# A change to a kernel

A Trainium2 kernel in raw Bass. Each change is traced through the code before it is run; then its result is given, and at the end why.

## The inputs

The reference program's inputs, by name, type and shape:

~~~text
x: float32 [4, 256, 128]
ctx_1024: float32 [4, 1601, 128]
L0_attn_w_attn: float32 [384, 128]
L0_attn_b_attn: float32 [384]
L0_attn_w_proj: float32 [128, 128]
L0_attn_b_proj: float32 [128]
L0_xattn_Wq: float32 [128, 128]
L0_xattn_bq: float32 [128]
L0_xattn_Wk: float32 [128, 128]
L0_xattn_bk: float32 [128]
L0_xattn_Wv: float32 [128, 128]
L0_xattn_bv: float32 [128]
L0_xattn_Wo: float32 [128, 128]
L0_xattn_bo: float32 [128]
L0_ffn_router_w: float32 [128, 8]
L0_ffn_router_b: float32 [8]
L0_ffn_routed_w1: float32 [8, 128, 64]
L0_ffn_routed_w3: float32 [8, 128, 64]
L0_ffn_routed_w2: float32 [8, 64, 128]
L0_ffn_shared_w1: float32 [2, 128, 64]
L0_ffn_shared_w3: float32 [2, 128, 64]
L0_ffn_shared_w2: float32 [2, 64, 128]
~~~

## The kernel

This version passes the check below. Parts that the changes do not touch are left out, as marked.

~~~python
from contextlib import ExitStack
import numpy as np
import concourse.bass as bass
from concourse import mybir
F32 = mybir.dt.float32
BF16 = mybir.dt.bfloat16
ALU = mybir.AluOpType
ACT = mybir.ActivationFunctionType
AX = mybir.AxisListType
B, T, C, S = 4, 256, 128, 1601
H = 16
D = C // H
P = 128
NT = T // P
NC = -(-S // P)
LAST = S - (NC - 1) * P
G = 4
HG = H // G
NP = H // 2
E_RT, E_SH, HID = 8, 2, 64
NB = (E_RT + E_SH) * HID // P
NB_RT = E_RT * HID // P
KEEP = 50
ROUNDS = 7
DUMMY = ROUNDS * 8 - KEEP
TOP = 2
GDUMMY = 8 - TOP
SCALE = float(1.0 / np.sqrt(np.float32(D)))
EPS = 1e-5
BIG = 1.0e30
TAKEN = -3.0e38
TAKEN_BELOW = -2.0e38
PARTS = 6
HEAD_ROWS = PARTS * D
QK_ROWS = 2 * HEAD_ROWS
VH = D + 1
VROW = H * VH
ALL_ROWS = QK_ROWS + 2
W_QKV, W_PROJ, W_XQ, W_XK, W_XV, W_XO = 0, 3 * C, 4 * C, 5 * C, 6 * C, 7 * C
W_R = 8 * C
W_1 = W_R + E_RT
W_3 = W_1 + NB * P
W_2 = W_3 + NB * P
W_ALL = W_2 + NB * P
B_Q, B_XQ, B_K, B_XK = range(4)
R_V, R_PROJ, R_XV, R_XO, R_R = 0, C, 2 * C, 3 * C, 4 * C
R_ALL = 4 * C + E_RT
PIECES = [(0, 401), (401, 400), (801, 400), (1201, 400)]
KBANKS = [(0, 512), (512, 512), (1024, 512), (1536, S - 1536)]
VGROUPS = [range(0, 4), range(4, 8), range(8, 12), range(12, 13)]
class Stage:
    def __init__(self, sem, per):
        self.sem, self.per = sem, per
    def now(self, b, n=None):
        return b * self.per + (self.per if n is None else n)
    def last(self, b, n=None):
        return (b - 1) * self.per + (self.per if n is None else n)
def wait_past(eng, sem, value):
    if value > 0:
        eng.wait_ge(sem, value)
class Slots:
    def __init__(self, filled, emptied, jobs, unsignalled=()):
        self.n = len(filled)
        self.jobs = jobs
        self.index = {job: i for i, job in enumerate(jobs)}
        self.filled_sems, self.emptied_sems = filled, emptied
        assert len(self.index) == len(jobs)
        self.fills, count = {}, [0] * self.n
        for i, (step, b) in enumerate(jobs):
            count[i % self.n] += step[0] not in unsignalled
            self.fills[step, b] = count[i % self.n]
    def at(self, job, b):
        return self.index[job, b] % self.n
    def use(self, job, b):
        return self.index[job, b] // self.n + 1
    def filled(self, job, b):
        return self.filled_sems[self.at(job, b)]
    def emptied(self, job, b):
        return self.emptied_sems[self.at(job, b)]
    def wait_filled(self, eng, job, b):
        eng.wait_ge(self.filled(job, b), self.fills[job, b])
    def wait_emptied(self, eng, job, b):
        eng.wait_ge(self.emptied(job, b), self.use(job, b))
    def wait_free(self, eng, job, b):
        wait_past(eng, self.emptied(job, b), self.use(job, b) - 1)
def build(nc, x, ctxT, w_all, col_bias, row_bias, out):
    with ExitStack() as ctx:
        def sb(name, shape, dt=F32):
            return ctx.enter_context(nc.sbuf_tensor(name, shape, dt))
        def ps(name, shape):
            return ctx.enter_context(nc.psum_tensor(name, shape, F32))
        def sem(name):
            return ctx.enter_context(nc.semaphore(name))
# ... lines 94 to 113 left out
        xnT = sb("xnT", [P, 3, T])
        qk = [sb("qk", [P, 2, T]), sb("q2", [P, 1, T])]
        qk_part = [sb("qk_part", [P, 3, 2, T], BF16), sb("q2_part", [P, 3, 1, T], BF16)]
        Qs = sb("Qs", [P, NP, 2, T], BF16)
        Ks = sb("Ks", [P, NP, T], BF16)
        Vs = sb("Vs", [P, NT * VROW + 32 - VH])
        S0 = sb("S0", [P, NT, T])
        nff = sb("nff", [P, NT, T + DUMMY])
        top = sb("top", [P, 2, NT, T + DUMMY])
        top8 = sb("top8", [P, NT, 8])
        bias = sb("bias", [P, NT, T])
        biasT = sb("biasT", [P, 3 * P])
        junk = sb("junk", [P, 2, NT, T])
        ones = junk[:].bitcast(BF16).rearrange("p i t n -> p (i t n)")[0:2, 0:S]
        smax = sb("smax", [P, NT, H])
        sm_neg = sb("sm_neg", [H, T])
        sm_part = sb("sm_part", [H, 2, T], BF16)
        biased = sb("biased", [P, 2, HG * T])
        probs = sb("probs", [P, 4, HG * T])
        yT = {k: sb(k + "yT", [P, G, T]) for k in "sx"}
        rden = {k: sb(k + "rden", [P, NT, H]) for k in "sx"}
        yrow = {k: sb(k + "yrow", [P, NT, C]) for k in "sx"}
        ycT = {k: sb(k + "ycT", [P, T]) for k in "sx"}
        x1 = sb("x1", [P, NT, C])
        x1b = sb("x1b", [P, 2, NT, C])
        kf = sb("kf", [P, S])
        k_part = sb("k_part", [P, 3, S], BF16)
        Kx = sb("Kx", [P, NP, S], BF16)
        Qx = [sb(f"Qx{i}", [P, NP, 2, T], BF16) for i in range(2)]
        Vx = sb("Vx", [P, 2, NC * VROW + 32 - VH])
        xmax4 = sb("xmax4", [P, 2, NT, HG, 4])
        xmax = sb("xmax", [P, 2, NT, HG])
        xm_neg = sb("xm_neg", [HG, T])
        xm_part = sb("xm_part", [HG, 2, 2, T], BF16)
        x2 = sb("x2", [P, NT, C])
        logits = sb("logits", [P, NT, E_RT + GDUMMY])
        ranked = sb("ranked", [P, NT, E_RT + GDUMMY])
        best8 = sb("best8", [P, NT, 8])
        neg_best = sb("neg_best", [P, NT, 1])
        eg = sb("eg", [P, NT, E_RT])
        egm = sb("egm", [P, NT, E_RT])
        gates = sb("gates", [P, NT, E_RT])
        gsum = sb("gsum", [P, NT, 1])
        grec = sb("grec", [P, NT, 1])
        gatesT = sb("gatesT", [E_RT, T])
        en = sb("en", [P, 2, T])
        sg = sb("sg", [P, 2, T])
        h13 = sb("h13", [P, 2, 2, T])
        hT = sb("hT", [P, NB, T])
        xout = sb("xout", [P, NT, C])
        scr_q = nc.dram_tensor("scr_q", (H, D, 6, T), BF16, kind="Internal").ap()
        scr_q2 = nc.dram_tensor("scr_q2", (H, D, 6, T), BF16, kind="Internal").ap()
        scr_k = nc.dram_tensor("scr_k", (H, D, 6, T), BF16, kind="Internal").ap()
        scr_xk = [nc.dram_tensor(f"scr_xk{b}", (H, D, 6, S), BF16, kind="Internal").ap() for b in range(B)]
        p_sc = [ps(f"p_sc{i}", [P, 2, 512]) for i in range(2)]
        p_pv = ps("p_pv", [P, 512])
        p_r = [ps(f"p_r{i}", [P, 512]) for i in range(3)]
        N = G * NC
        prep = [(0, "load"), (1, ("stats", 0)), (2, ("norm", 0)), (3, "xn1T"), (5, "qk"), (15, "v"), (20, "xb")]
        prep += [(6 + i, ("split", 0, i)) for i in range(4)] + [(6 + n, ("k", n)) for n in range(4)]
        prep += [(10, "qk_write"), (12, "qk_read")] + [(10 + 3 * i, ("k_split", i)) for i in range(4)]
        prep += [(14, "score0"), (15, "ff")] + [(16 + r, ("top", r)) for r in range(ROUNDS)]
        prep += [(23, "drop"), (24, "bias"), (25, "biasT")]
        prep += [(26 + h // 2, ("smax", h)) for h in range(H)] + [(34, "smT"), (35, "sm_split"), (36, "sm_send")]
        prep += [(41 + 2 * g, ("ssum", g)) for g in range(G)]
        prep += [(38 + i, ("sscore", i)) for i in range(G * NT)] + [(39 + i, ("sexp", i)) for i in range(G * NT)]
        prep += [(22, "k_write")]
        prep += [(49 + t, ("sy", t)) for t in range(NT)] + [(51, "sycT"), (52, "sproj"), (53, ("stats", 1)),
                                                            (54, ("norm", 1)), (55, "xn2T"), (56, "q2")]
        prep += [(57 + i, ("split", 1, i)) for i in range(4)] + [(61, "q2_write"), (62, "q2_read")]
        tail = [(3 + t, ("xy", t)) for t in range(NT)] + [(5, "xycT"), (6, "xproj"), (7, ("stats", 2)),
                                                          (8, ("norm", 2)), (9, "xn3T"), (11, "router"), (12, "gate1"),
                                                          (13, "gate2"), (14, "gate3"), (15, "gatesT")]
        tail += [(16 + 2 * n, ("h13", n)) for n in range(NB)] + [(17 + 2 * n, ("en1", n)) for n in range(NB)]
        tail += [(18 + 2 * n, ("h", n)) for n in range(NB)] + [(21 + 2 * n, ("gate", n)) for n in range(NB_RT)]
        tail += [(28, "ffn"), (29, "store")]
        pieces = [("xmax", g, t, j, n) for g in range(G) for t in range(NT) for j in range(HG)
                  for n in range(len(PIECES))]
        PG = len(pieces) // G
        LEAD, TURN = PG + 10, 3
        FIRST = -(-LEAD * N // len(pieces)) + 64
        EARLY = 12
        events = []
        for b in range(B):
            t0 = N * b
            start = t0 - FIRST - (EARLY if b else 0)
            events += [(start + t, 1, step, b) for t, step in prep]
            events += [(start + (11 if b < 2 else 48) + n, 1, ("vx", n), b) for n in range(len(VGROUPS))]
            for g in range(G):
                t = t0 - N + NC * (g + 1) + 1 if b else start + 30
                events.append((t, 1, ("kx_read", g), b))
                events.append((t0 + NC * (g + 1) + 1, 1, ("keep", g), b))
            for i in range(N):
                g, c = divmod(i, NC)
                events.append((t0 + i, 1.2, ("score", g, c), b))
                events.append((t0 + i + 1, 3, ("sum", g, c), b))
            for m, piece in enumerate(pieces):
                at = lambda m: t0 + (m - LEAD) * N / len(pieces)
                events.append((int(at(m) // 1), 2, piece, b))
                if (m + 1) % PG == 0:
                    g = piece[1]
                    events.append((int(at(m) // 1), 2, ("xmax8", g), b))
                    events.append((int(at(m + TURN) // 1), 2.5, ("xmT", g), b))
            events += [(t0 + N + t, 1, step, b) for t, step in tail]
        events.sort(key=lambda e: (e[0], e[1]))
        order = [(step, b) for _, _, step, b in events]
        in_ring = {"xn1T", "xn2T", "xn3T", "qk", "v", "k", "vx", "score0", "ff", "biasT", "smax", "smT", "ssum", "sy",
                   "sycT", "sproj", "q2", "xmax", "xmT", "xy", "xycT", "xproj", "router", "gatesT", "h13", "gate", "ffn"}
        def kind(step):
            return step if isinstance(step, str) else step[0]
        ring_jobs = [(step, b) for step, b in order if kind(step) in in_ring]
        score_jobs = [(step, b) for step, b in order if kind(step) in ("sscore", "score")]
        exp_jobs = [(step, b) for step, b in order if kind(step) in ("sexp", "score")]
        stages = []
        def stage(name, per):
            stages.append(Stage(sem(name), per))
            return stages[-1]
        def slots(name, n, jobs, unsignalled=()):
            return Slots([sem(f"{name}_filled{i}") for i in range(n)], [sem(f"{name}_emptied{i}") for i in range(n)], jobs,
                         unsignalled)
        ring = slots("ring", 3, ring_jobs, unsignalled=("ssum",))
        sc = slots("scores", 2, score_jobs)
        pr = slots("probs", 4, exp_jobs)
        scores_added = stage("scores_added", G * NT)
        def wait_scores_taken(eng, job, b):
            i = sc.index[job, b] - sc.n
            if i >= 0:
                before, bb = score_jobs[i]
                if before[0] == "sscore":
                    eng.wait_ge(scores_added.sem, scores_added.now(bb, before[1] + 1))
                else:
                    pr.wait_filled(eng, before, bb)
        sums_kept = stage("sums_kept", G)
        w_in, rows_set, const_step, consts, colbs_ready, ones_set, ones_in = sem("w_in"), sem("rows_set"), sem("const_step"), sem("consts"), sem("colbs_ready"), sem("ones_set"), sem("ones_in")
        x_in, ctx_in = stage("x_in", 16), stage("ctx_in", 16)
        ln_step = [stage(f"ln{k}_step", 4) for k in range(3)]
        xn_ready = [stage(f"xn{k}_ready", 2) for k in range(3)]
        var_ready = [stage(f"var{k}_ready", 1) for k in range(3)]
        rstd_ready = [stage(f"rstd{k}_ready", 1) for k in range(3)]
        part_step = [stage("qk_part_step", 3), stage("q2_part_step", 3)]
        part_ready = [stage("qk_part_ready", 1), stage("q2_part_ready", 1)]
        sqk_written, sqk_packed = stage("sqk_written", 96), stage("sqk_packed", 48)
        q2_written, q2_packed = stage("q2_written", 48), stage("q2_packed", 32)
        top_step = stage("top_step", 4 * ROUNDS)
        drop_ready, bias_ready = stage("drop_ready", 1), stage("bias_ready", 1)
        smax_first = stage("smax_first", H)
        sm_step, sm_ready, sm_packed = stage("sm_step", 1), stage("sm_ready", 1), stage("sm_packed", 32)
        rden_ready = {k: stage(k + "rden_ready", NT) for k in "sx"}
        xb_ready, x1b_ready = stage("xb_ready", 1), stage("x1b_ready", 1)
        kpart_step, kpart_ready = stage("kpart_step", 3), stage("kpart_ready", 1)
        xk_written = stage("xk_written", 48)
        xk_packed = [stage(f"xk_packed{g}", 16) for g in range(G)]
        xmax_ready = stage("xmax_ready", G)
        xm_step, xm_ready = stage("xm_step", G), stage("xm_ready", G)
        xm_packed = [stage(f"xm_packed{g}", 32) for g in range(G)]
        gate_step, eg_ready, gates_ready = stage("gate_step", 8), stage("eg_ready", 2), stage("gates_ready", 1)
        en_ready, en1_ready = stage("en_ready", NB), stage("en1_ready", NB)
        h_step, h_ready = stage("h_step", 2 * NB), stage("h_ready", NB)
        stored = stage("stored", 16)
        block = ctx.enter_context(nc.Block())
        @block.sync
        def _(sp):
            sp.dma_start(w[:], w_all).then_inc(w_in, 16)
            sp.dma_start(colb[:], col_bias).then_inc(w_in, 16)
            sp.dma_start(rowb[:], row_bias.to_broadcast([P, R_ALL])).then_inc(w_in, 16)
            sp.wait_ge(ones_set, 1)
            for keys, n in ((Ks, T), (Kx, S)):
                sp.dma_start(keys[QK_ROWS:ALL_ROWS], ones[0:2, 0:n].unsqueeze(1).to_broadcast([2, NP, n])).then_inc(ones_in, 16)
            sp.wait_ge(rows_set, 1)
            def to_scratch(scratch, src, repeat, done):
                dst = scratch.rearrange("h d c n -> (h d) c n")
                n = src.shape[-1]
                for k, (c0, width) in enumerate(((0, 3), (3, 2), (5, 1))):
                    part = src[:, k:k + 1, :].to_broadcast([P, width, n]) if repeat else src[:, 0:width, :]
                    sp.dma_start(dst[:, c0:c0 + width, :], part).then_inc(done.sem, 16)
            def keys_from_scratch(dst, scratch, p0, p1, done):
                src = scratch.rearrange("(p s) d c n -> (s d c) p n", s=2)
                sp.dma_start(dst[0:QK_ROWS, p0:p1, :], src[:, p0:p1, :]).then_inc(done.sem, 16)
            def queries_from_scratch(dst, scratch, done):
                src = scratch.rearrange("(p s) d c n -> s (d c) p n", s=2)
                for s in range(2):
                    sp.dma_start(dst[s * HEAD_ROWS:(s + 1) * HEAD_ROWS, :, s, :], src[s]).then_inc(done.sem, 16)
            def max_rows(dst, part, p0, p1, done):
                for r in range(2):
                    row = dst[QK_ROWS + r:QK_ROWS + r + 1, p0:p1].rearrange("o p s n -> o (p s) n")
                    sp.dma_start(row, part[:, r, :]).then_inc(done.sem, 16)
            for step, b in order:
                if step == "load":
                    wait_past(sp, xn_ready[0].sem, xn_ready[0].last(b))
                    wait_past(sp, xb_ready.sem, xb_ready.last(b))
                    sp.dma_start(xin[:], x[b].rearrange("(t p) c -> p t c", p=P)).then_inc(x_in.sem, 16)
                    if b:
                        ring.wait_filled(sp, ("vx", 3), b - 1)
                    sp.dma_start(ctx_sb[:], ctxT[b]).then_inc(ctx_in.sem, 16)
                elif step == "qk_write":
                    sp.wait_ge(part_ready[0].sem, part_ready[0].now(b))
                    to_scratch(scr_q, qk_part[0][:, :, 0, :], True, sqk_written)
                    to_scratch(scr_k, qk_part[0][:, :, 1, :], False, sqk_written)
                elif step == "qk_read":
                    sp.wait_ge(sqk_written.sem, sqk_written.now(b))
                    queries_from_scratch(Qs, scr_q, sqk_packed)
                    keys_from_scratch(Ks, scr_k, 0, NP, sqk_packed)
                elif step == "k_write":
                    sp.wait_ge(kpart_ready.sem, kpart_ready.now(b))
                    to_scratch(scr_xk[b], k_part[:], False, xk_written)
                elif step[0] == "kx_read":
                    g = step[1]
                    sp.wait_ge(xk_written.sem, xk_written.now(b))
                    if b:
                        sc.wait_filled(sp, ("score", g, NC - 1), b - 1)
                    keys_from_scratch(Kx, scr_xk[b], 2 * g, 2 * g + 2, xk_packed[g])
                elif step == "sm_send":
                    sp.wait_ge(sm_ready.sem, sm_ready.now(b))
                    max_rows(Qs, sm_part, 0, NP, sm_packed)
                elif step == "q2_write":
                    sp.wait_ge(part_ready[1].sem, part_ready[1].now(b))
                    to_scratch(scr_q2, qk_part[1][:, :, 0, :], True, q2_written)
                elif step == "q2_read":
                    sp.wait_ge(q2_written.sem, q2_written.now(b))
                    sp.wait_ge(rows_set, 3)
                    if b > 1:
                        sc.wait_filled(sp, ("score", G - 1, NC - 1), b - 2)
                    queries_from_scratch(Qx[b % 2], scr_q2, q2_packed)
                elif step[0] == "xmT":
                    g = step[1]
                    sp.wait_ge(xm_ready.sem, xm_ready.now(b, g + 1))
                    max_rows(Qx[b % 2], xm_part[:, g % 2], 2 * g, 2 * g + 2, xm_packed[g])
                elif step == "store":
                    ring.wait_emptied(sp, "ffn", b)
                    sp.dma_start(out[b].rearrange("(t p) c -> p t c", p=P), xout[:]).then_inc(stored.sem, 16)
            sp.wait_ge(stored.sem, stored.now(B - 1))
        @block.gpsimd
        def _(pool):
            count = [0]
            def step(ins):
                count[0] += 1
                ins.then_inc(const_step, 1)
                pool.wait_ge(const_step, count[0])
            nc.gpsimd.memset(ident[:], 0.0)
            nc.gpsimd.memset(neg_before[:], -1.0)
# ... lines 354 to 362 left out
            step(nc.gpsimd.memset(Vx[:], 0.0))
            nc.gpsimd.memset(Vs[:, 0:NT * VROW].rearrange("p (h d) -> p h d", d=VH)[:, :, D:VH], 1.0)
            for i in range(2):
                nc.gpsimd.memset(Vx[:, i, 0:NC * VROW].rearrange("p (h d) -> p h d", d=VH)[:, :, D:VH], 1.0)
            nc.gpsimd.affine_select(out=ident[:], in_=ident[:], compare_op=ALU.not_equal, fill=1.0, base=0,
                                    pattern=[[-1, P]], channel_multiplier=1)
            nc.gpsimd.affine_select(out=neg_before[:], in_=neg_before[:], compare_op=ALU.is_gt, fill=0.0, base=0,
                                    pattern=[[1, P]], channel_multiplier=-1)
            nc.gpsimd.affine_select(out=acausal[:], in_=acausal[:], compare_op=ALU.is_ge, fill=-BIG, base=0,
                                    pattern=[[P, NT], [-1, T]], channel_multiplier=1)
            nc.gpsimd.affine_select(out=off_diag[:], in_=off_diag[:], compare_op=ALU.not_equal, fill=0.0, base=0,
                                    pattern=[[P, NT], [-1, T]], channel_multiplier=1)
            step(nc.gpsimd.affine_select(out=earlier[:], in_=earlier[:], compare_op=ALU.is_gt, fill=0.0, base=0,
                                         pattern=[[P, NT], [-1, T]], channel_multiplier=1))
            nc.gpsimd.memset(earlier[:, :, 0:1], 0.0)
            step(nc.gpsimd.affine_select(out=expert_rows[:], in_=expert_rows[:], compare_op=ALU.is_ge, fill=0.0,
                                         base=0, pattern=[[P, NB_RT], [1, P]], channel_multiplier=-HID))
            nc.gpsimd.affine_select(out=expert_rows[:], in_=expert_rows[:], compare_op=ALU.is_ge, fill=0.0,
                                    base=HID - 1, pattern=[[-P, NB_RT], [-1, P]],
                                    channel_multiplier=HID).then_inc(consts, 1)
            pool.wait_ge(w_in, 48)
            def row(r0):
                return rowb[:, r0:r0 + C].unsqueeze(1).to_broadcast([P, NT, C])
            for step, b in order:
                if step[0] == "stats":
                    k = step[1]
                    pool.wait_ge(ln_step[k].sem, ln_step[k].now(b))
                    nc.gpsimd.tensor_scalar(var_eps[:, k], mv[:, k, :, 1:2], EPS, None, ALU.add).then_inc(var_ready[k].sem, 1)
                    pool.wait_ge(var_ready[k].sem, var_ready[k].now(b))
                    nc.gpsimd.tensor_tensor(rstd[:, k], var_eps[:, k], minus_half[:], ALU.pow).then_inc(rstd_ready[k].sem, 1)
                elif step == "xb":
                    pool.wait_ge(x_in.sem, x_in.now(b))
                    if b:
                        ring.wait_emptied(pool, "sproj", b - 1)
                    nc.gpsimd.tensor_tensor(xb[:], xin[:], row(R_PROJ), ALU.add).then_inc(xb_ready.sem, 1)
                elif step[0] == "k_split":
                    i = step[1]
                    if i in (1, 3):
                        pool.wait_ge(kpart_step.sem, kpart_step.now(b, i))
                    if i == 1:
                        nc.gpsimd.tensor_tensor(kf[:], kf[:], k_part[:, 0, :], ALU.subtract).then_inc(kpart_step.sem, 1)
                    elif i == 3:
                        nc.gpsimd.tensor_tensor(k_part[:, 2, :], kf[:], k_part[:, 1, :],
                                                ALU.subtract).then_inc(kpart_ready.sem, 1)
                elif step == "sm_split":
                    ring.wait_emptied(pool, "smT", b)
                    nc.gpsimd.tensor_copy(sm_part[:, 0, :], sm_neg[:]).then_inc(sm_step.sem, 1)
                    pool.wait_ge(sm_step.sem, sm_step.now(b))
                    nc.gpsimd.tensor_tensor(sm_part[:, 1, :], sm_neg[:], sm_part[:, 0, :],
                                            ALU.subtract).then_inc(sm_ready.sem, 1)
                elif step == "q2":
                    ring.wait_emptied(pool, "sproj", b)
                    if b > 1:
                        ring.wait_emptied(pool, "xproj", b - 2)
                    nc.gpsimd.tensor_tensor(x1b[:, b % 2], x1[:], row(R_XO), ALU.add).then_inc(x1b_ready.sem, 1)
                elif step[0] == "xmT":
                    g = step[1]
                    ring.wait_emptied(pool, step, b)
                    if g >= 2:
                        pool.wait_ge(xm_packed[g - 2].sem, xm_packed[g - 2].now(b))
                    elif b:
                        pool.wait_ge(xm_packed[G - 2 + g].sem, xm_packed[G - 2 + g].last(b))
                    nc.gpsimd.tensor_copy(xm_part[:, g % 2, 0, :], xm_neg[:]).then_inc(xm_step.sem, 1)
                    pool.wait_ge(xm_step.sem, xm_step.now(b, g + 1))
                    nc.gpsimd.tensor_tensor(xm_part[:, g % 2, 1, :], xm_neg[:], xm_part[:, g % 2, 0, :],
                                            ALU.subtract).then_inc(xm_ready.sem, 1)
                elif step[0] == "en1":
                    n = step[1]
                    pool.wait_ge(en_ready.sem, en_ready.now(b, n + 1))
                    nc.gpsimd.tensor_scalar(en[:, n % 2], en[:, n % 2], 1.0, None, ALU.add).then_inc(en1_ready.sem, 1)
                elif step[0] == "h":
                    n = step[1]
                    k = n % 2
                    pool.wait_ge(h_step.sem, h_step.now(b, 2 * n + 1))
                    ring.wait_emptied(pool, ("h13", n), b)
                    nc.gpsimd.tensor_tensor(sg[:, k, :], h13[:, k, 0, :], sg[:, k, :], ALU.mult).then_inc(h_step.sem, 1)
                    pool.wait_ge(h_step.sem, h_step.now(b, 2 * n + 2))
                    nc.gpsimd.tensor_tensor(sg[:, k, :] if n < NB_RT else hT[:, n, :], h13[:, k, 1, :], sg[:, k, :],
                                            ALU.mult).then_inc(h_ready.sem, 1)
        @block.tensor
        def _(pe):
            pe.wait_ge(w_in, 48)
            pe.wait_ge(consts, 1)
            def turn(job, src, b):
                ring.wait_free(pe, job, b)
                for t in range(NT):
                    last = pe.transpose(p_r[ring.at(job, b)][0:src.shape[2], t * P:(t + 1) * P], src[:, t, :], ident[:])
                last.then_inc(ring.filled(job, b), 1)
            def sums(out_ps, V, probs_at, rows, g, k, lo, width, first, last_k):
                for j in range(HG):
                    v0 = k * VROW + (HG * g + j) * VH
                    mm = pe.matmul(out_ps[32 * j:32 * j + 32, lo:lo + width], V[0:rows, v0:v0 + 32],
                                   probs[0:rows, probs_at, j * width:(j + 1) * width], start=first, stop=last_k,
                                   skip_group_check=True)
                return mm
            for step, b in order:
                name = kind(step)
                o = p_r[ring.at(step, b)] if name in in_ring else None
                if name == "xn1T":
                    pe.wait_ge(xn_ready[0].sem, xn_ready[0].now(b))
                    turn(step, xn[:, 0], b)
                elif name == "qk":
                    ring.wait_emptied(pe, "xn1T", b)
                    ring.wait_free(pe, step, b)
                    for i in range(2):
                        mm = pe.matmul(o[:, i * T:(i + 1) * T], w[:, W_QKV + i * C:W_QKV + (i + 1) * C], xnT[:, 0],
                                       start=True, stop=True)
                    mm.then_inc(ring.filled(step, b), 1)
                elif name == "v":
                    ring.wait_free(pe, step, b)
                    for t in range(NT):
                        mm = pe.matmul(o[:, t * C:(t + 1) * C], xnT[:, 0, t * P:(t + 1) * P],
                                       w[:, W_QKV + 2 * C:W_QKV + 3 * C], start=True, stop=True)
                    mm.then_inc(ring.filled(step, b), 1)
                elif name == "k":
                    k0, width = KBANKS[step[1]]
                    pe.wait_ge(ctx_in.sem, ctx_in.now(b))
                    ring.wait_free(pe, step, b)
                    pe.matmul(o[:, 0:width], w[:, W_XK:W_XK + C], ctx_sb[:, k0:k0 + width],
                              start=True, stop=True).then_inc(ring.filled(step, b), 1)
                elif name == "vx":
                    ring.wait_free(pe, step, b)
                    for i, c in enumerate(VGROUPS[step[1]]):
                        rows = min(P, S - c * P)
                        mm = pe.matmul(o[0:rows, i * C:(i + 1) * C], ctx_sb[:, c * P:c * P + rows],
                                       w[:, W_XV:W_XV + C], start=True, stop=True)
                    mm.then_inc(ring.filled(step, b), 1)
                elif name == "score0":
                    pe.wait_ge(sqk_packed.sem, sqk_packed.now(b))
                    ring.wait_free(pe, step, b)
                    for t in range(NT):
                        mm = pe.matmul(o[:, t * T:(t + 1) * T], Qs[0:QK_ROWS, 0, 0, t * P:(t + 1) * P],
                                       Ks[0:QK_ROWS, 0, :], start=True, stop=True)
                    mm.then_inc(ring.filled(step, b), 1)
                elif name == "ff":
                    ring.wait_emptied(pe, "score0", b)
                    ring.wait_free(pe, step, b)
                    pe.matmul(o[:, 0:T], neg_before[:], S0[:, 0, :], start=True, stop=True)
                    pe.matmul(o[:, T:2 * T], neg_ones[:], S0[:, 0, :], start=True, stop=False)
                    pe.matmul(o[:, T:2 * T], neg_before[:], S0[:, 1, :], start=False,
                              stop=True).then_inc(ring.filled(step, b), 1)
                elif name == "biasT":
                    pe.wait_ge(bias_ready.sem, bias_ready.now(b))
                    ring.wait_free(pe, step, b)
                    pe.transpose(o[:, 0:P], bias[:, 0, 0:P], ident[:])
                    pe.transpose(o[:, P:2 * P], bias[:, 1, 0:P], ident[:])
                    pe.transpose(o[:, 2 * P:3 * P], bias[:, 1, P:T], ident[:]).then_inc(ring.filled(step, b), 1)
                elif name == "smax":
                    h = step[1]
                    ring.wait_free(pe, step, b)
# ... lines 513 to 619 left out
                elif name == "gatesT":
                    pe.wait_ge(gates_ready.sem, gates_ready.now(b))
                    turn(step, gates, b)
                elif name == "h13":
                    n = step[1]
                    ring.wait_free(pe, step, b)
# ... lines 626 to 635 left out
                elif name == "ffn":
                    for n in range(NB_RT):
                        ring.wait_emptied(pe, ("gate", n), b)
                    pe.wait_ge(h_ready.sem, h_ready.now(b))
                    ring.wait_free(pe, step, b)
                    for t in range(NT):
                        for n in range(NB):
                            mm = pe.matmul(o[:, t * C:(t + 1) * C], hT[:, n, t * P:(t + 1) * P],
                                           w[:, W_2 + n * P:W_2 + (n + 1) * P], start=(n == 0), stop=(n == NB - 1))
                    mm.then_inc(ring.filled(step, b), 1)
        @block.scalar
        def _(act):
            act.wait_ge(w_in, 48)
            act.wait_ge(colbs_ready, 1)
            def evacuate(dst, job, width, b, parts=P, **kw):
                ring.wait_filled(act, job, b)
                nc.scalar.activation(dst, p_r[ring.at(job, b)][0:parts, 0:width], kw.pop("func", ACT.Copy), **kw).then_inc(
                    ring.emptied(job, b), 1)
            for step, b in order:
# ... lines 655 to 716 left out
                elif name == "gatesT":
                    evacuate(gatesT[:], step, T, b, parts=E_RT)
                elif name == "h13":
                    n = step[1]
                    ring.wait_filled(act, step, b)
                    if n >= 2:
                        act.wait_ge(en1_ready.sem, en1_ready.now(b, n - 1))
                        act.wait_ge(h_ready.sem, h_ready.now(b, n - 1))
                    o = p_r[ring.at(step, b)]
                    nc.scalar.activation(en[:, n % 2, :], o[:, 0:T], ACT.Exp, scale=-1.0).then_inc(en_ready.sem, 1)
                    nc.scalar.activation(h13[:, n % 2].rearrange("p i n -> p (i n)"), o[:],
                                         ACT.Copy).then_inc(ring.emptied(step, b), 1)
        @block.vector
        def _(dve):
# ... lines 731 to 735 left out
            def heads_from(ps, r0, rows, m):
                return (ps[0:rows, 0:m * C].rearrange("p (t h d) -> p t h d", t=m, d=D),
                        rowb[0:rows, r0:r0 + C].rearrange("p (h d) -> p h d", d=D).unsqueeze(1).to_broadcast([rows, m, H, D]))
            for step, b in order:
# ... lines 740 to 850 left out
                        ring.wait_emptied(dve, "biasT", b)
                    if i >= 2:
                        pr.wait_filled(dve, ("sexp", i - 2), b)
                    elif b:
                        pr.wait_filled(dve, ("sexp", G * NT - 2 + i), b - 1)
                    four = [P, 2, 2, width]
                    nc.vector.tensor_tensor(biased[:, i % 2, 0:HG * width].rearrange("p (s q n) -> p s q n", s=2, q=2),
                                            p_sc[sc.at(step, b)][:, :, 0:2 * width].rearrange("p s (q n) -> p s q n", q=2),
                                            biasT[:, k * T:k * T + width].unsqueeze(1).unsqueeze(1).to_broadcast(four),
                                            ALU.add).then_inc(scores_added.sem, 1)
                elif name in ("sy", "xy"):
                    t, k = step[1], name[0]
                    ring.wait_filled(dve, step, b)
                    v = o[:].rearrange("p (h c) -> p h c", c=32)
                    nc.vector.reciprocal(rden[k][:, t, :], v[:, :, D]).then_inc(rden_ready[k].sem, 1)
                    dve.wait_ge(rden_ready[k].sem, rden_ready[k].now(b, t + 1))
                    nc.vector.tensor_tensor(yrow[k][:, t, :].rearrange("p (h d) -> p h d", d=D), v[:, :, 0:D],
                                            rden[k][:, t, :].unsqueeze(2).to_broadcast([P, H, D]),
                                            ALU.mult).then_inc(ring.emptied(step, b), 1)
                elif name == "sproj":
                    ring.wait_filled(dve, step, b)
                    dve.wait_ge(xb_ready.sem, xb_ready.now(b))
                    if b:
                        dve.wait_ge(x1b_ready.sem, x1b_ready.last(b))
                    nc.vector.tensor_tensor(x1[:], o[:, 0:NT * C].rearrange("p (t c) -> p t c", t=NT), xb[:],
                                            ALU.add).then_inc(ring.emptied(step, b), 1)
                elif name == "xmax":
                    _, g, t, j, n = step
                    ring.wait_filled(dve, step, b)
                    nc.vector.tensor_reduce(xmax4[:, g % 2, t, j, n:n + 1], o[:, 0:PIECES[n][1]], AX.X,
                                            ALU.max).then_inc(ring.emptied(step, b), 1)
                elif name == "xmax8":
                    g = step[1]
                    ring.wait_emptied(dve, ("xmax", g, NT - 1, HG - 1, 3), b)
                    nc.vector.tensor_reduce(xmax[:, g % 2], xmax4[:, g % 2], AX.X, ALU.max).then_inc(xmax_ready.sem, 1)
                elif name == "xproj":
                    ring.wait_filled(dve, step, b)
                    dve.wait_ge(x1b_ready.sem, x1b_ready.now(b))
                    nc.vector.tensor_tensor(x2[:], o[:, 0:NT * C].rearrange("p (t c) -> p t c", t=NT), x1b[:, b % 2],
                                            ALU.add).then_inc(ring.emptied(step, b), 1)
                elif name == "router":
                    ring.wait_filled(dve, step, b)
                    nc.vector.tensor_tensor(logits[:, :, 0:E_RT], o[:, 0:NT * E_RT].rearrange("p (t e) -> p t e", t=NT),
                                            rowb[:, R_R:R_R + E_RT].unsqueeze(1).to_broadcast([P, NT, E_RT]),
                                            ALU.add).then_inc(ring.emptied(step, b), 1)
                elif name == "gate1":
                    s = gate_step
                    ring.wait_emptied(dve, "router", b)
                    for t in range(NT):
                        nc.vector.max(best8[:, t, :], logits[:, t, :]).then_inc(s.sem, 1)
                    dve.wait_ge(s.sem, s.now(b, 2))
                    for t in range(NT):
                        nc.vector.match_replace(ranked[:, t, :], best8[:, t, :], logits[:, t, :], TAKEN).then_inc(s.sem, 1)
                    nc.vector.tensor_scalar(neg_best[:], best8[:, :, GDUMMY:GDUMMY + 1], -1.0, None, ALU.mult).then_inc(s.sem, 1)
                elif name == "gate3":
                    s = gate_step
                    dve.wait_ge(eg_ready.sem, eg_ready.now(b))
                    dve.wait_ge(s.sem, s.now(b, 5))
                    nc.vector.scalar_tensor_tensor(out=egm[:], in0=ranked[:, :, 0:E_RT], scalar=TAKEN_BELOW, in1=eg[:],
                                                   op0=ALU.is_lt, op1=ALU.mult).then_inc(s.sem, 1)
                    dve.wait_ge(s.sem, s.now(b, 6))
                    nc.vector.tensor_reduce(gsum[:], egm[:], AX.X, ALU.add).then_inc(s.sem, 1)
                    dve.wait_ge(s.sem, s.now(b, 7))
                    nc.vector.reciprocal(grec[:], gsum[:]).then_inc(s.sem, 1)
                    dve.wait_ge(s.sem, s.now(b, 8))
                    nc.vector.tensor_tensor(gates[:], egm[:], grec[:].to_broadcast([P, NT, E_RT]),
                                            ALU.mult).then_inc(gates_ready.sem, 1)
                elif name == "h":
                    n = step[1]
                    k = n % 2
                    dve.wait_ge(en1_ready.sem, en1_ready.now(b, n + 1))
                    if n >= 2:
                        ring.wait_emptied(dve, ("gate", n - 2), b)
                    nc.vector.reciprocal(sg[:, k, :], en[:, k, :]).then_inc(h_step.sem, 1)
                elif name == "gate":
                    n = step[1]
                    ring.wait_filled(dve, step, b)
                    dve.wait_ge(h_ready.sem, h_ready.now(b, n + 1))
                    nc.vector.tensor_tensor(hT[:, n, :], o[:, 0:T], sg[:, n % 2, :],
                                            ALU.mult).then_inc(ring.emptied(step, b), 1)
                elif name == "ffn":
                    ring.wait_filled(dve, step, b)
                    wait_past(dve, stored.sem, stored.last(b))
                    nc.vector.tensor_tensor(xout[:], o[:, 0:NT * C].rearrange("p (t c) -> p t c", t=NT), x2[:],
                                            ALU.add).then_inc(ring.emptied(step, b), 1)
def kernel(x, ctx_1024, L0_attn_w_attn, L0_attn_b_attn, L0_attn_w_proj, L0_attn_b_proj, L0_xattn_Wq, L0_xattn_bq,
           L0_xattn_Wk, L0_xattn_bk, L0_xattn_Wv, L0_xattn_bv, L0_xattn_Wo, L0_xattn_bo, L0_ffn_router_w,
           L0_ffn_router_b, L0_ffn_routed_w1, L0_ffn_routed_w3, L0_ffn_routed_w2, L0_ffn_shared_w1,
           L0_ffn_shared_w3, L0_ffn_shared_w2):
    import concourse.bacc as bacc
    from concourse.bass_utils import run_bass_kernel_spmd
    def wide(routed, shared):
        both = np.concatenate([np.asarray(routed), np.asarray(shared)], 0)
        return both.transpose(1, 0, 2).reshape(C, -1)
    w2 = np.concatenate([np.asarray(L0_ffn_routed_w2), np.asarray(L0_ffn_shared_w2)], 0)
    w2 = w2.reshape(NB, P, C).transpose(1, 0, 2).reshape(P, NB * C)
    b_attn = np.asarray(L0_attn_b_attn)
    arrays = {
        "x": np.asarray(x),
        "ctxT": np.asarray(ctx_1024).transpose(0, 2, 1),
        "w_all": np.concatenate([np.asarray(L0_attn_w_attn).T, np.asarray(L0_attn_w_proj).T, np.asarray(L0_xattn_Wq).T,
                                 np.asarray(L0_xattn_Wk).T, np.asarray(L0_xattn_Wv).T, np.asarray(L0_xattn_Wo).T,
                                 np.asarray(L0_ffn_router_w), wide(L0_ffn_routed_w1, L0_ffn_shared_w1),
                                 wide(L0_ffn_routed_w3, L0_ffn_shared_w3), w2], 1),
        "col_bias": np.stack([b_attn[0:C], np.asarray(L0_xattn_bq), b_attn[C:2 * C], np.asarray(L0_xattn_bk)], 1),
        "row_bias": np.concatenate([b_attn[2 * C:], np.asarray(L0_attn_b_proj), np.asarray(L0_xattn_bv),
                                    np.asarray(L0_xattn_bo), np.asarray(L0_ffn_router_b)])[None],
    }
    nc = bacc.Bacc("TRN2", target_bir_lowering=False, num_devices=1)
    arrays = {f"in_{k}": np.ascontiguousarray(v) for k, v in arrays.items()}
    args = [nc.dram_tensor(k, v.shape, mybir.dt.from_np(v.dtype), kind="ExternalInput").ap() for k, v in arrays.items()]
    args.append(nc.dram_tensor("out_x", (B, T, C), F32, kind="ExternalOutput").ap())
    build(nc, *args)
    return run_bass_kernel_spmd(nc, [arrays], core_ids=[0]).results[0]["out_x"]
~~~

## The check

Each version is built for the chip and then run in the instruction-level simulator with its race detector on. The run must end, and the outputs must be finite and agree with the reference within bounds. A version can fail by a data race, a semaphore race, a deadlock, NaN or inf, wrong values, a read of memory that it has not written, or a refusal by the build. The simulator fills memory that was never written with NaN and refuses most reads of bytes that still belong to an earlier tile.

## Change 1, to the kernel above

~~~diff
--- before.py
+++ after.py
@@ -184,7 +184,7 @@
         tail = [(3 + t, ("xy", t)) for t in range(NT)] + [(5, "xycT"), (6, "xproj"), (7, ("stats", 2)),
                                                           (8, ("norm", 2)), (9, "xn3T"), (11, "router"), (12, "gate1"),
                                                           (13, "gate2"), (14, "gate3"), (15, "gatesT")]
-        tail += [(16 + 2 * n, ("h13", n)) for n in range(NB)] + [(17 + 2 * n, ("en1", n)) for n in range(NB)]
+        tail += [(16 + 2 * n, ("h13", n)) for n in range(NB)] + [(16 + 2 * n, ("en1", n)) for n in range(NB)]
         tail += [(18 + 2 * n, ("h", n)) for n in range(NB)] + [(21 + 2 * n, ("gate", n)) for n in range(NB_RT)]
         tail += [(28, "ffn"), (29, "store")]
         pieces = [("xmax", g, t, j, n) for g in range(G) for t in range(NT) for j in range(HG)
~~~

### Trace

1. The diff has one hunk. In `tail`, `("en1", n)` moves from time `17 + 2 * n` to `16 + 2 * n` for n = 0..4 (NB = 10·64/128 = 5). No buffer, shape or semaphore declaration changes. Only the place of each en1 in `order` moves, which reaches `en`, `sg`, `h13`, `en_ready`, `en1_ready`, `h_step` and `h_ready`.

2. New order. Events sort by (time, priority), all of these have priority 1, and the sort is stable over insertion order: h13 list, en1 list, h list, gate list. At 16: h13 0, en1 0. At 18: h13 1, en1 1, h 0. At 20: h13 2, en1 2, h 1. At 21: gate 0. At 22: h13 3, en1 3, h 2. At 24: h13 4, en1 4, h 3. At 26: h 4. On GpSimd the old sequence was en1 0, h 0, en1 1, h 1, and so on. The new one is en1 0, en1 1, h 0, en1 2, h 1, en1 3, h 2, en1 4, h 3, h 4. `en1` is not in `in_ring`, so slot assignment does not move.

3. Does the earlier en1 deadlock? GpSimd's en1 n waits `en_ready.now(b, n + 1)`, raised by ScalarE's h13 n. For n >= 2 that step waits `en1_ready.now(b, n - 1)` and `h_ready.now(b, n - 1)`, meaning en1 n-2 and h n-2 are done. For n = 2 these are en1 0 and h 0, both ahead of en1 2 on GpSimd. For n = 4 they are en1 2 and h 2, ahead of en1 4. On VectorE, h 2 waits for gate 0, which needs h 0. There is no cycle here.

4. Is `en` overwritten too early? h13 2 writes `en[:, 0]` after `h_ready` covers h 0. h 0 itself waited for reciprocal 0, the reader of that slot. `h13[:, 0]` is also read by h 0 before that count. These rotations close on `act.wait_ge(h_ready.sem, h_ready.now(b, n - 1))`.

5. Does `h_step` still count what its waits mean? It has two writers: VectorE's `nc.vector.reciprocal(sg[:, k, :], en[:, k, :]).then_inc(h_step.sem, 1)` and GpSimd's first multiply in h. GpSimd waits 2n+1 for the reciprocal and 2n+2 for its own multiply, so the intended sequence is R0=1, M0=2, R1=3, M1=4.

   What keeps R1 behind M0? VectorE's h 1 waits only `en1_ready.now(b, 2)`; the gate wait has `if n >= 2`. Under the old order en1 1 was issued after h 0's wait for M0, so that wait carried the order. Now en1 1 is ahead of h 0 and needs only h13 1, for which ScalarE has no h wait at n = 1. R1 therefore may increment before M0 completes.

6. Values for batch 0: R0 makes 1, and GpSimd passes `now(0, 1)` and starts M0. R1 may then make 2 while M0 runs. `pool.wait_ge(h_step.sem, h_step.now(b, 2 * n + 2))` with value 2 can be met by R0+R1 or by R0+M0. In the former case the second multiply reads `sg[:, 0]` without waiting for M0's write. Same-engine issue order gives no cover here: the Trainium skill's GPSIMD page says a Pool instruction's completion gates only what waits on its semaphore.

7. Could another VectorE step between h 0 and h 1 restore the order? In batches 0 to 2 later batches' events interleave, and some of VectorE's code is left out. Batch 3 settles it: no later batch exists, and its own events from time 18 to 20 after N are only h13, en1 and h. VectorE's part of those has the printed waits alone, and gate 0, which waits for `h_ready`, comes after h 1.

8. Middle and last trips. R2 waits for gate 0, hence h 0, but not h 1: the wait for 4 can be met by R2 in place of M1. R4 waits for gate 2, hence h 2, but not h 3: the wait for 8 can be met by R4 in place of M3. The lead is at most one reciprocal. `sg` itself is not overwritten early: R2's write of `sg[:, 0]` follows gate 0, the last reader.

9. Weighing. The certain fault on every schedule is that R(n+1) and M(n) increment `h_step` unordered, with a wait on GpSimd that either can meet. The read of `sg` that may overtake M(n) is its consequence and depends on timing. Wrong values would depend on it too. The forecast is a semaphore race on `h_step`.

Verdict before the run: it fails with a semaphore race (chance of passing: 4 in 100).

### Result

The version failed with a semaphore race.

~~~text
SemaphoreRace: DVE (I-6869) increments semaphore 179:h_step from 2 to 3 and is not ordered after Pool (I-423)'s wait for it >= 2, which can be met by Pool (I-421) (incremented it to 2) and also by this update: on hardware the wait may pass after either.
~~~

## Trying a fix

Step 5 found it: DVE (I-6869) is reciprocal 1, Pool (I-421) the first multiply of `h` 0, and Pool (I-423) waits for `h_step` >= 2 before the second. Reciprocal n must follow multiply n-1, so `h_step` needs a wait for 2n on VectorE.

~~~diff
--- before.py
+++ after.py
@@ -920,4 +920,6 @@
                     k = n % 2
                     dve.wait_ge(en1_ready.sem, en1_ready.now(b, n + 1))
+                    if n:
+                        dve.wait_ge(h_step.sem, h_step.now(b, 2 * n))
                     if n >= 2:
                         ring.wait_emptied(dve, ("gate", n - 2), b)
~~~

For n = 1..4 the wait restores the sequence R0, M0, R1, M1 in every batch, so a count of 2n+2 can be met only by Mn. M(n-1) belongs to an earlier step of `order` and needs only reciprocal n-1, so no cycle arises. The early `en1` order stays. The remaining risk is a second race hidden by the first, but `en1_ready` and `h_ready` each have one writing engine. A pass is expected. Chance of passing: 93 in 100.

The patched version passed the check.

The run confirms that the `h_step` wait removes the race while `en1` stays early; it was not run on a chip. The patch cures the fault but gives up the overlap of reciprocal n with multiply n-1, an order only the shared counter needs. Separate counters would keep it. The forecast's "needs only reciprocal n-1" is false: the multiply also waits for `h13` n-1 to be emptied. No cycle follows.

## Why change 1 failed

The deciding rule is that of a counter with two writers: an increment that a wait did not count, and that could meet the wait in place of a counted one, must be ordered after the wait, or after the increments that it counted. Before the change, `en1` n+1 stood on GpSimd behind the wait of `h` n for 2n+2, and `en1_ready` carried that order to reciprocal n+1 on VectorE. The change put `en1` n+1 ahead of that wait.

Chip harm is unclear. The second multiply could read `sg[:, k, :]` without the first one's completion. Both multiplies start at partition 0, though, and the stale read measured in the Trainium skill's GPSIMD page concerns a different core. Wrong values were not shown.

The trace in hindsight. The forecast was right, by the true cause. Step 5 decided it. The orders in step 2 and the counts in steps 6 and 8 (2, 4, 8) recount correctly.

Step 6 overreaches in "Same-engine issue order gives no cover here": the page adds that a core starts the next instruction after finishing its share, and its stale-read warning names a different core. Here both operands start at partition 0, so the page leaves cover open.

Step 7 leans partly on left-out VectorE lines. The message settles its doubt for the reported pair: nothing else ordered the increment. Step 8's later pairs were not reported by the failing run; the patched version orders them as well, since its wait holds for n = 1 to 4.

To carry over. When a change moves a step earlier on one engine, list the waits it used to stand behind, and check each semaphore incremented by two engines for a wait that the other engine's next increment could now meet.
